# A change to a kernel

A Trainium2 kernel in raw Bass. Each change is traced through the code before it is run; then its result is given, and at the end why.

## The inputs

From the reference program:

~~~python
kernel_name = 'mk_flamingo_gated_d2_seqx_r4_5f97be'
~~~

The reference program's inputs, by name, type and shape:

~~~text
x: float32 [1, 2048, 256]
ctx_2048: float32 [1, 1601, 512]
mask_BxS2_if0: int32 [1, 1601]
g_xattn: float32 [2]
g_ffn: float32 [2]
L0_xattn_W_in: float32 [256, 256]
L0_xattn_b_in: float32 [256]
L0_xattn_g_res: float32 [256]
L0_xattn_g_init: float32 [512]
L0_ffn_base_w: float32 [256, 256]
L0_ffn_base_b: float32 [256]
L0_ffn_lora_A: float32 [256, 8]
L0_ffn_lora_B: float32 [8, 8, 256]
L0_ffn_router_w: float32 [8, 256]
L0_ffn_router_b: float32 [8]
L1_xattn_w_qkv: float32 [768, 256]
L1_xattn_w_proj: float32 [256, 256]
L1_xattn_b_proj: float32 [256]
L1_ffn_expert_weights: float32 [2048, 2]
L1_ffn_expert_indices: int32 [2048, 2]
L1_ffn_w1_A: float32 [512, 256]
L1_ffn_w1_B: float32 [512, 1024]
L1_ffn_w2_A: float32 [512, 1024]
L1_ffn_w2_B: float32 [512, 256]
~~~

## The kernel

This version passes the check below. Parts that the changes do not touch are left out, as marked.

~~~python
import math
from contextlib import ExitStack
import numpy as np
import concourse.bass as bass
from concourse import mybir
F32 = mybir.dt.float32
BF16 = mybir.dt.bfloat16
I32 = mybir.dt.int32
U32 = mybir.dt.uint32
ALU = mybir.AluOpType
ACT = mybir.ActivationFunctionType
AX = mybir.AxisListType.X
P = 128
T, C = 2048, 256
CC = C // P
NT = T // P
U = 4
NC = 1601
CT = -(-NC // P)
TAIL = NC - (CT - 1) * P
HEADS, D = 16, 16
G = 4
NG = HEADS // G
QB = 512
NQ = T // QB
KEYS = T + NC
KT = NT + CT
KPAD = KT * P
CH = 512
NCH = -(-KEYS // CH)
SLOTS = 6
K_RUNS = ((0, 3), (0, 2), (0, 1))
Q_RUNS = ((0, 3), (1, 2), (2, 1))
K_LOADS, Q_LOADS = len(K_RUNS), SLOTS
SR = SLOTS * D
E, RK, FF = 8, 64, 1024
NF = FF // P
NP = E // 2
R8 = 8
LN_EPS = 1e-5
PR = 3
C_ID, C_TRI, C_ONE, C_L0, C_L1, C_EC = 0, P, 2 * P, 3 * P, 4 * P, 5 * P
C_ALL = C_EC + NP
def width(c):
    return min(CH, KEYS - c * CH)
def rows(kt):
    return P if kt < KT - 1 else TAIL
def build(nc, a, out):
# ... lines 49 to 51 left out
    qd = nc.dram_tensor("q_parts", (3 * D, HEADS, T), BF16)
    kd = nc.dram_tensor("k_parts", (3 * D, HEADS, KPAD), BF16)
    depool = nc.dram_tensor("depool", (CT * P, C), F32)
    ctx = ExitStack()
    with ctx:
        def sb(name, shape, dtype=F32, stack=ctx):
            return stack.enter_context(nc.sbuf_tensor(name, shape, dtype))
        def sem(name):
            return ctx.enter_context(nc.semaphore(name))
        sc_ps = [ctx.enter_context(nc.psum_tensor(f"sc_ps{i}", [P, 2, 512], F32)) for i in range(2)]
        pv_ps = ctx.enter_context(nc.psum_tensor("pv_ps", [P, 512], F32))
        mx_ps = [ctx.enter_context(nc.psum_tensor(f"mx_ps{i}", [P, 512], F32)) for i in range(3)]
# ... lines 64 to 66 left out
        X = sb("X", [P, NT, C])
# ... lines 68 to 71 left out
        gates = sb("gates", [P, 4])
        gates_in = sb("gates_in", [P, 4])
        bn = sb("bn", [P, U, 6])
# ... lines 75 to 79 left out
        xs = [sb(f"xs{u}", [P, C]) for u in range(U)]
        hT = [sb(f"hT{u}", [P, CC, P]) for u in range(U)]
        tmp = [sb(f"tmp{u}", [P, C]) for u in range(U)]
        mvu = sb("mvu", [P, U, 2])
        xnew = [sb(f"xnew{u}", [P, C]) for u in range(U)]
        w_pr = sb("w_pr", [P, CC, C])
        b_pr = sb("b_pr", [P, C])
        attn = sb("attn", [P, NT, C])
        values = ExitStack()
        V = sb("V", [P, KT, C], F32, values)
# ... lines 90 to 92 left out
        tanh_done, sq_done = sem("tanh_done"), sem("sq_done")
        sqrt_in, sqrt_out = sem("sqrt_in"), sem("sqrt_out")
        cum_in, cum_mm, hot_ready, cnt_mm, cum2_in, cum2_mm, plug_ready = (sem(n) for n in (
            "cum_in", "cum_mm", "hot_ready", "cnt_mm", "cum2_in", "cum2_mm", "plug_ready"))
        u_ready, dep_mm, dep_ev, dep_out, gathered = (sem(n) for n in ("u_ready", "dep_mm", "dep_ev", "dep_out", "gathered"))
        ck_tr, ck_p0, ck_r1, ck_p1, ck_p2 = (sem(n) for n in ("ck_tr", "ck_p0", "ck_r1", "ck_p1", "ck_p2"))
        ck_out = sem("ck_out")
        ph = {}
        for n in "abce":
            for s in ("xs_ready", "xT_mm", "hT_ready", "out_mm"):
                ph[n, s] = sem(f"{n}_{s}")
        lg_ready, ex_ready, m64_ready, m64_tr, m64_ev, lora_mm = (sem(n) for n in (
            "lg_ready", "ex_ready", "m64_ready", "m64_tr", "m64_ev", "lora_mm"))
        c_p0, c_r1, c_p1, c_p2 = (sem(n) for n in ("c_p0", "c_r1", "c_p1", "c_p2"))
        qk_out = [sem(f"qk_out{b}") for b in range(NT // U)]
        km_in = [sem(f"km_in{c}") for c in range(NCH)]
        kx_in = [sem(f"kx_in{c}") for c in range(NCH)]
        q_in = [sem(f"q_in{i}") for i in range(NQ)]
        fill_done, vg_ready, qk_mm, exp_done, pv_mm, mx_mm, mx_red = (sem(n) for n in (
            "fill_done", "vg_ready", "qk_mm", "exp_done", "pv_mm", "mx_mm", "mx_red"))
        mst_ready, mrow_mm, mrow_ready, m_in, oT_ready, oT_tr, norm_done = (sem(n) for n in (
            "mst_ready", "mrow_mm", "mrow_ready", "m_in", "oT_ready", "oT_tr", "norm_done"))
        moe_w_in, tok_in, f_xs, f_tr, f_hT, s1_mm, u_ev, s2_mm, gelu_done, s3_mm, z_ready, y_mm, y_done, y_out = (
            sem(n) for n in ("moe_w_in", "tok_in", "f_xs", "f_tr", "f_hT", "s1_mm", "u_ev", "s2_mm",
# ... lines 117 to 147 left out
        gate = [sb(f"gate{u}", [P, R8], BF16, early) for u in range(U)]
# ... lines 149 to 151 left out
        PB = sb("PB", [P, 3, 4, T], BF16, later)
        CP = sb("CP", [P, 3, CC, CT * P], BF16, later)
        GB = sb("GB", [P, NT, C], F32, later)
# ... lines 155 to 157 left out
        CK = sb("CK", [P, CT, C], F32, early)
        UU = sb("UU", [P, CT, C], F32, early)
        sb("to_PB_end", [P, 3 * 4 * T // 2 - T - 2 * CT * C], F32, early)
        HOT = sb("HOT", [P, CT, T], BF16, early)
        early.close()
        att = ExitStack()
        KX = sb("KX", [P, G, KEYS], BF16, att)
        Vg = sb("Vg", [P, KT, G, 2 * D], F32, att)
        PX = [sb(f"PX{i}", [P, G, QB], F32, att) for i in range(PR)]
# ... lines 167 to 173 left out
        KM = sb("KM", [P, G, KEYS], BF16, att)
        QS = [sb(f"QS{i}", [P, G, QB], BF16, att) for i in range(NQ)]
# ... lines 176 to 185 left out
        XT = sb("XT", [P, CC, T], F32, moe)
        UT = sb("UT", [P, NP, QB], F32, moe)
        GE = [sb(f"GE{i}", [P, 2, QB], F32, moe) for i in range(2)]
        CB = sb("CB", [P, NP, QB], F32, moe)
        CB1 = sb("CB1", [P, QB], F32, moe)
        Z = sb("Z", [P, NP, QB], F32, moe)
# ... lines 192 to 194 left out
        def step_of(kt, i):
            if kt >= PR:
                return KT * i + kt - PR
            return KT * (i - 1) + max(k for k in range(KT) if k % PR == kt % PR)
        M_OPS = 4 * G * NCH
        FIRST = T // CH
        NARROW = NCH - 1
        M_ORDER = [(c, q) for c in [*range(FIRST, NARROW), *range(FIRST)] for q in range(4 * G)]
        for q in range(4 * G):
            M_ORDER.insert(8 + 7 * q, (NARROW, q))
        M_FREE = [M_ORDER.index((c, 4 * G - 1)) + 1 for c in range(NCH)]
        LEAD = 4
        def m_ops(kt):
            at = range(M_OPS * (kt + LEAD) // KT, M_OPS * (kt + 1 + LEAD) // KT)
            return [(1 + n // M_OPS, n % M_OPS) for n in at]
        NEGATE = KT - LEAD
        TURN = NEGATE + 1
# ... lines 212 to 218 left out
        def ring_bank(use):
            return mx_ps[ring_at[use] % 3]
        def taken(g, last_use):
            kind, qb, kt, k = last_use
            i = g * NQ + qb
            known = isinstance(g, int)
            if kind == "m":
                ahead, n = m_ops(kt)[k]
                if known and not 0 <= i + ahead < NG * NQ:
                    return None
                return mx_red, (i + ahead) * M_OPS + n + 1
            if kind == "out":
                return None if known and i < 1 else (norm_done, i)
            return None if known and not 0 <= i + 1 < NG * NQ else (mrow_ready, i + 2)
        def wait_ring(pe, g, use):
            at = ring_at[use] - 3
            while at > -len(ring):
                before = ring[at]
                got = before and taken(g if at >= 0 else g - 1, before)
                if got:
                    pe.wait_ge(*got)
                    return
                at -= 3
        XT_AT = [6, 12, 18, 24]
        DEP_PIECES = [slice(0, 5), slice(5, 9), slice(9, CT)]
        N_W = 11
        TOKB = [slice(4 * i, 4 * i + 4) for i in range(NQ)]
        BODIES = NT // U
        def all_parts_out(eng):
            for done in qk_out:
                eng.wait_ge(done, 16 * 6)
        LOOPED = BODIES - 2
        def tile(i, u, ahead):
            t = i * U + u + ahead
            if isinstance(i, int) and not 0 <= t < NT:
                return None
            return t, (u + ahead) % U
        def run_slots(eng, slot, enter=None, leave=None, mark=None):
            for u in range(-2, U):
                slot(-1, u)
            if mark:
                mark()
            with eng.Fori(0, LOOPED) as i:
                if enter:
                    enter(i)
                for u in range(U):
                    slot(i, u)
            if leave:
                leave()
            for i in range(LOOPED, BODIES):
                for u in range(U):
                    slot(i, u)
        @block.sync
        def _(sp):
# ... lines 273 to 289 left out
            def parts_out(i):
                sp.wait_ge(c_p2, i * U + U)
                tok = slice(i * QB, i * QB + QB)
                for s in range(3):
                    sp.dma_start(kd[D * s:D * s + D].rearrange("(c d) h t -> (d h) c t", c=CC)[:, :, tok], PB[:, s, CC:2 * CC, tok]).then_inc(qk_out[i], 16)
                    sp.dma_start(qd[D * s:D * s + D].rearrange("(c d) h t -> (d h) c t", c=CC)[:, :, tok], PB[:, s, 0:CC, tok]).then_inc(qk_out[i], 16)
            def load_q(g, qb):
                at = 0
                for part, n in Q_RUNS:
                    for _ in range(n):
                        src = qd[D * part:D * part + D, bass.ds(g * G, G), qb * QB:(qb + 1) * QB]
                        sp.dma_start(QS[qb][at:at + D, :, :], src).then_inc(q_in[qb], 16)
                        at += D
            def load_k(dst, done, g, c):
                cols = slice(c * CH, c * CH + width(c))
                at = 0
                for part, n in K_RUNS:
                    src = kd[D * part:D * (part + n), bass.ds(g * G, G), cols]
                    sp.dma_start(dst[at:at + n * D, :, cols], src).then_inc(done[c], 16)
                    at += n * D
            def load_m(j):
                sp.wait_ge(mrow_ready, j + 1)
                sp.dma_start(QS[(j if isinstance(j, int) else 0) % NQ][SR:SR + 3, :, :], mrow[:, :]).then_inc(m_in, 16)
# ... lines 313 to 329 left out
            def group(g, last):
                for qb in range(NQ):
                    i = g * NQ + qb
                    sp.wait_ge(qk_mm, i * 2 * KT + 1)
                    if not last or qb + 2 < NQ:
                        load_q(g + (qb + 2) // NQ, (qb + 2) % NQ)
                    if last and qb == NQ - 1:
                        continue
                    if qb == NQ - 2 and not last:
                        for c in sorted(range(NCH), key=lambda c: max(M_FREE[c], M_FREE[0])):
                            sp.wait_ge(mx_mm, (i + 1) * M_OPS + max(M_FREE[c], M_FREE[0]))
                            load_k(KM, km_in, g + 1, c)
                    if qb == NQ - 1:
                        for c in range(NCH - 2):
                            sp.wait_ge(qk_mm, i * 2 * KT + 2 * 4 * (c + 1))
                            load_k(KX, kx_in, g + 1, c)
                    sp.wait_ge(mrow_ready, i + 2)
                    sp.dma_start(QS[(qb + 1) % NQ][SR:SR + 3, :, :], mrow[:, :]).then_inc(m_in, 16)
                    if qb == NQ - 1:
                        for c in range(NCH - 2, NCH):
                            sp.wait_ge(qk_mm, i * 2 * KT + min(2 * 4 * (c + 1), 2 * KT))
                            load_k(KX, kx_in, g + 1, c)
# ... lines 352 to 354 left out
            group(NG - 1, True)
            sp.wait_ge(norm_done, NG * NQ)
            sp.dma_start(w1a[:, :, :], a["w1a"].rearrange("(c p) n -> p c n", p=P)).then_inc(moe_w_in, 16)
            for e in range(E):
# ... lines 359 to 389 left out
            def copy_v(g, c):
                n = min(4, KT - 4 * c)
                r = P if 4 * c + n < KT else TAIL
                src = V[0:r, 4 * c:4 * c + n, bass.ds(g * G * D, G * D)].rearrange("p k (h d) -> p k h d", h=G)
                pool.tensor_copy(Vg[0:r, 4 * c:4 * c + n, :, 0:D], src).then_inc(vg_ready, 1)
# ... lines 395 to 401 left out
        def _(act):
            act.dma_start(gates_in[:, 0:4], a["gates"].to_broadcast([P, 4])).then_inc(weights_in, 16)
            act.dma_start(w_in[:, :, :], a["w_in"].rearrange("(c p) n -> p c n", p=P)).then_inc(weights_in, 16)
            act.dma_start(w_b0[:, :, :], a["w_b0"].rearrange("(c p) n -> p c n", p=P)).then_inc(weights_in, 16)
            act.dma_start(w_lb[:, :], a["w_lb"]).then_inc(weights_in, 16)
            act.dma_start(b_in[:, :], a["b_in"].to_broadcast([P, C])).then_inc(weights_in, 16)
            act.dma_start(b_b0[:, :], a["b_b0"].to_broadcast([P, C])).then_inc(weights_in, 16)
            act.dma_start(b_pr[:, :], a["b_pr"].to_broadcast([P, C])).then_inc(weights_in, 16)
            act.dma_start(b_rt[:, :], a["b_rt"].to_broadcast([P, R8])).then_inc(weights_in, 16)
            act.dma_start(g_ini[:, :], a["g_ini"].to_broadcast([P, C])).then_inc(weights_in, 16)
            act.dma_start(g_res[:, :], a["g_res"]).then_inc(weights_in, 16)
            act.dma_start(bn[:, 0, :], a["consts"][:, 0:6]).then_inc(weights_in, 16)
            act.wait_ge(weights_in, 16 * N_W)
            act.activation(gates[:, :], gates_in[:, :], ACT.Tanh).then_inc(tanh_done, 1)
            act.wait_ge(ck_in, 32)
            for j in range(CT):
                act.activation(sq_junk[:, :], CK[:, j, :], ACT.Square, accum_out=ss[:, j:j + 1]).then_inc(sq_done, 1)
                act.wait_ge(sq_done, j + 1)
            def sqrt(dst, src, n):
                act.wait_ge(sqrt_in, n)
                act.activation(dst, src, ACT.Sqrt).then_inc(sqrt_out, 1)
            sqrt(crt[:, :], crs[:, :], 1)
            for k in range(2 * 4):
                blk, c = divmod(k, CC)
                n = min(4, CT - 4 * blk) * P
                cols = slice(blk * QB, blk * QB + n)
                act.wait_ge(ck_tr, k + 1)
                act.activation(CP[:, 0, c, cols], tr_bank[k % 4][:, 0:n], ACT.Copy).then_inc(ck_p0, 1)
                act.wait_ge(ck_r1, k + 1)
                act.activation(CP[:, 1, c, cols], rest[k % 4][:, 0:n], ACT.Copy).then_inc(ck_p1, 1)
            sqrt(lns[:, :], lnv[:, :], 2)
            sqrt(lns[:, :], lnv[:, :], 3)
            def slot_a(i, u):
                if at := tile(i, u, 4):
                    act.wait_ge(ph["a", "xT_mm"], at[0] + 1)
                    for c in range(CC):
                        ins = act.activation(hT[at[1]][:, c, :], tr_bank[at[1]][:, c * P:(c + 1) * P], ACT.Copy, scale=g_res[:, c:c + 1])
                    ins.then_inc(ph["a", "hT_ready"], 1)
            run_slots(act, slot_a)
            def copy_hT(n, at):
                if at:
                    t, u = at
                    act.wait_ge(ph[n, "xT_mm"], t + 1)
                    act.activation(hT[u][:, :, :].rearrange("p c t -> p (c t)"), tr_bank[u][:, 0:C], ACT.Copy).then_inc(ph[n, "hT_ready"], 1)
            sqrt(lns[:, :], lnv[:, :], 4)
            def slot_b(i, u):
                if at := tile(i, u, 3):
                    t, w = at
                    act.wait_ge(lg_ready, t + 1)
                    act.activation(ex[w][:, :], lg[w][:, :], ACT.Exp, accum_out=esum[w][:, :]).then_inc(ex_ready, 1)
                if at := tile(i, u, 2):
                    t, w = at
                    act.wait_ge(m64_tr, t + 1)
                    act.activation(m64T[w][:, :], tr_bank[w][0:RK, C:C + P], ACT.Copy, scale=2.0).then_inc(m64_ev, 1)
                copy_hT("b", tile(i, u, 5))
            run_slots(act, slot_b)
            sqrt(lns[:, :], lnv[:, :], 5)
            def slot_c(i, u):
                if at := tile(i, u, 1):
                    t, w = at
                    act.wait_ge(ph["c", "out_mm"], t + 1)
                    act.activation(PB[:, 0, :, bass.ds(t * P, P)], out_bank[w].rearrange("p (k t) -> p k t", k=4), ACT.Copy).then_inc(c_p0, 1)
                if at := tile(i, u, 0):
                    t, w = at
                    act.wait_ge(c_r1, t + 1)
                    act.activation(PB[:, 1, :, bass.ds(t * P, P)], rest[w][:, :].rearrange("p (k t) -> p k t", k=4), ACT.Copy).then_inc(c_p1, 1)
                copy_hT("c", tile(i, u, 3))
            run_slots(act, slot_c)
            all_parts_out(act)
            act.wait_ge(ck_out, 16 * 3)
            act.wait_ge(c_p2, NT)
            act.sem_inc(exp_done, EXP0)
            def keep_turned(j, qb):
                act.wait_ge(mrow_mm, j + 1)
                if not (isinstance(j, int) and j == 0):
                    act.wait_ge(m_in, 16 * j)
                act.activation(mrow[:, :], ring_bank(("turn", qb, TURN, 0))[0:3 * G, :], ACT.Copy).then_inc(mrow_ready, 1)
            def evacuate(i):
                act.wait_ge(pv_mm, PV0 + KT * (i + 1))
                if not (isinstance(i, int) and i == 0):
                    act.wait_ge(oT_tr, i)
                act.activation(oT[:, :], pv_ps[:, :], ACT.Copy).then_inc(oT_ready, 1)
            def group_exps(g):
                for qb in range(NQ):
                    i = g * NQ + qb
                    known = isinstance(g, int)
                    for kt in range(KT):
                        r = rows(kt)
                        if kt == TURN + 1 and not (known and i + 1 >= NG * NQ):
                            keep_turned(i + 1, qb)
                        for p in range(2):
                            if p == 0:
                                act.wait_ge(pv_mm, PV0 + step_of(kt, i) + 1)
                            act.wait_ge(qk_mm, i * 2 * KT + 2 * kt + p + 1)
                            act.activation(PX[kt % PR][0:r, 2 * p:2 * p + 2, :], sc_ps[p][0:r, :, :], ACT.Exp,
                                           scale=D ** -0.5).then_inc(exp_done, 1)
                        if kt == 0 and not (known and i == 0):
                            evacuate(i - 1)
            keep_turned(0, NQ - 1)
            group_exps(0)
            with act.Fori(1, NG - 1) as g:
                group_exps(g)
            group_exps(NG - 1)
            evacuate(NG * NQ - 1)
            run_slots(act, lambda i, u: copy_hT("e", tile(i, u, 4)))
            sqrt(lns[:, :], lnv[:, :], 6)
            def keep_xT(b, u):
                act.wait_ge(f_tr, b * 4 + u + 1)
                act.activation(XT[:, :, bass.ds(b * QB + u * P, P)], mx_ps[u % 2][:, 0:C].rearrange("p (c t) -> p c t", c=CC),
                               ACT.Copy).then_inc(f_hT, 1)
            def token_block(b, last):
                for p in range(NP):
                    act.wait_ge(s1_mm, b * NP + p + 1)
                    act.activation(UT[:, p, :], mx_ps[p % 2][:, :], ACT.Copy).then_inc(u_ev, 1)
                for n in range(NP * NF):
                    act.wait_ge(s2_mm, b * (NP * NF) + n + 1)
                    act.activation(GE[n % 2][:, :, :], sc_ps[n % 2][:, :, :], ACT.Gelu).then_inc(gelu_done, 1)
                    if n in XT_AT and not last:
                        keep_xT(b + 1, XT_AT.index(n))
            for u in range(4):
# ... lines 522 to 526 left out
        def _(v):
            cnt = [0]
            base = [0]
            def steps(ins):
                cnt[0] += 1
                ins.then_inc(dve, 1)
                return cnt[0]
            def after(n):
                v.wait_ge(dve, base[0] + n)
            def link(ins):
                after(steps(ins))
            def enter(i, per):
                base[0] = fixed[0] + i * per
                cnt[0] = 0
            def leave(n, per):
                assert cnt[0] == per, (cnt[0], per)
                fixed[0] += n * per
                base[0], cnt[0] = fixed[0], 0
            def mark():
                fixed[0] = base[0] + cnt[0]
# ... lines 547 to 558 left out
            for j in range(CT):
                v.tensor_scalar(HOT[:, j, :], iota[:, :], bidx[:, j:j + 1], None, ALU.is_equal).then_inc(hot_ready, 1)
            v.wait_ge(cnt_mm, 1)
            v.tensor_scalar(bnd[:, :], tr_bank[1][:, 0:NT], 1.0, None, ALU.min).then_inc(cum2_in, 1)
            v.wait_ge(cum2_mm, 1)
            link(v.tensor_tensor_scan(off2[:, :], ones[:, 0:NT], tr_bank[2][:, NT:2 * NT], 0.0, ALU.mult, ALU.add))
# ... lines 565 to 578 left out
            link(v.scalar_tensor_tensor(out=crs[:, :], in0=crt[:, :], scalar=float(C), in1=ss[:, :], op0=ALU.mult, op1=ALU.add))
            v.tensor_scalar(crs[:, :], crs[:, :], 1.0 / (2 * C), 1e-5, ALU.mult, ALU.add).then_inc(sqrt_in, 1)
            v.wait_ge(sqrt_out, 1)
            link(v.reciprocal(crs[:, :], crt[:, :]))
            link(v.tensor_scalar(crs[:, :], crs[:, :], u_scale, None, ALU.mult))
            v.wait_ge(weights_in, 16 * N_W)
            for j in range(CT):
                v.scalar_tensor_tensor(out=UU[:, j, :], in0=CK[:, j, :], scalar=crs[:, j:j + 1], in1=g_ini[:, :],
                                       op0=ALU.mult, op1=ALU.mult).then_inc(u_ready, 1)
            for j in range(CT):
                v.wait_ge(dep_mm, min(j + 2, CT))
                v.tensor_tensor(out=UU[:, j, :].rearrange("p (h d) -> p d h", h=HEADS),
                                in0=out_bank[j % 4][:, 0:C].rearrange("p (d h) -> p d h", h=HEADS),
                                in1=b_in[:, :].rearrange("p (h d) -> p d h", h=HEADS), op=ALU.add).then_inc(dep_ev, 1)
            for k in range(2 * 4):
                blk, c = divmod(k, CC)
# ... lines 595 to 600 left out
            def update(fresh, stats, n, bias, gate, beside, source, ahead):
                beside = iter(beside)
                def between():
                    for step in beside:
                        step()
                        return
                if stats:
                    ts, us = stats
                    n_stats = steps(v.bn_stats(bn[:, us, :], xnew[us][:, :]))
                between()
                if fresh:
                    tf, uf = fresh
                    v.wait_ge(lora_mm if n == "b" else ph[n, "out_mm"], tf + 1)
                    n_sum = steps(v.tensor_tensor(out=tmp[uf][:, :], in0=out_bank[uf][:, 0:C], in1=bias(tf), op=ALU.add))
                between()
                if stats:
                    after(n_stats)
                    steps(v.tensor_scalar(X[:, ts, :], xnew[us][:, :], 1.0, None, ALU.mult))
                    n_aggr = steps(v.bn_aggr(mvu[:, us, :], bn[:, us, :]))
                between()
                if fresh:
                    after(n_sum)
                    n_new = steps(v.scalar_tensor_tensor(out=xnew[uf][:, :], in0=tmp[uf][:, :], scalar=gates[:, gate:gate + 1],
                                                         in1=X[:, tf, :], op0=ALU.mult, op1=ALU.add))
                between()
                if stats:
                    after(n_aggr)
                    steps(v.tensor_scalar(mv[:, ts, :], mvu[:, us, :], 1.0, None, ALU.mult))
                for step in beside:
                    step()
                source(ahead)
                if fresh:
                    after(n_new)
            def layernorm_scale(n):
                v.tensor_scalar(lnv[:, :], mv[:, :, 1], 1.0, LN_EPS, ALU.mult, ALU.add).then_inc(sqrt_in, 1)
                v.wait_ge(sqrt_out, n)
                link(v.reciprocal(rstd[:, :], lns[:, :]))
            def normalise(at, scale, done):
                if not at:
                    return
                t, u = at
                v.tensor_scalar(xs[u][:, :], X[:, t, :], mv[:, t, 0:1], scale[:, bass.ds(t, 1)],
                                ALU.subtract, ALU.mult).then_inc(done, 1)
            v.wait_ge(x_in, 16)
            mark()
            for t in range(NT):
                steps(v.bn_stats(bn[:, t % U, :], X[:, t, :]))
                if t:
                    after(cnt[0] - 1)
                    steps(v.bn_aggr(mv[:, t - 1, :], bn[:, (t - 1) % U, :]))
            after(cnt[0])
            link(v.bn_aggr(mv[:, NT - 1, :], bn[:, (NT - 1) % U, :]))
            layernorm_scale(2)
            link(v.tensor_tensor(out=rstd2[:, :], in0=rstd[:, :], in1=rstd[:, :], op=ALU.mult))
            link(v.tensor_tensor(out=rstd2[:, :], in0=rstd2[:, :], in1=mv[:, :, 1], op=ALU.mult))
            v.tensor_scalar(lnv[:, :], rstd2[:, :], 1.0, 1e-5, ALU.mult, ALU.add).then_inc(sqrt_in, 1)
            v.wait_ge(sqrt_out, 3)
            link(v.reciprocal(rstd2[:, :], lns[:, :]))
            link(v.tensor_tensor(out=rstd[:, :], in0=rstd[:, :], in1=rstd2[:, :], op=ALU.mult))
            v.wait_ge(tanh_done, 1)
            def slots(slot, per):
                run_slots(v, slot, lambda i: enter(i, per * U), lambda: leave(LOOPED, per * U), mark)
                after(cnt[0])
                mark()
            def linear_slots(n, source, bias, gate, ready=lambda: None):
                def slot(i, u):
                    fresh, stats = tile(i, u, 1), tile(i, u, 0)
                    if fresh and not stats:
                        ready()
                    update(fresh, stats, n, bias, gate, [], source, tile(i, u, 5))
                slots(slot, 6)
            linear_slots("a", lambda at: normalise(at, rstd, ph["a", "xs_ready"]), lambda t: GB[:, t, :], 0,
                         lambda: v.wait_ge(gathered, 16 * NT))
            layernorm_scale(4)
            def slot_b(i, u):
                beside = []
                at3, at2 = tile(i, u, 3), tile(i, u, 2)
                number = {}
                if at3:
                    t3, w3 = at3
                    def logits():
                        v.wait_ge(ph["b", "out_mm"], t3 + 1)
                        number["lg"] = steps(v.tensor_tensor(out=lg[w3][:, :], in0=out_bank[w3][:, C:C + R8], in1=b_rt[:, :], op=ALU.add))
                    def logits_max():
                        after(number["lg"])
                        number["max"] = steps(v.reduce_max(lmx[w3][:, :], lg[w3][:, :], AX))
                    def logits_less_max():
                        after(number["max"])
                        v.tensor_scalar(lg[w3][:, :], lg[w3][:, :], lmx[w3][:, :], None, ALU.subtract).then_inc(lg_ready, 1)
                if at2:
                    t2, w2 = at2
                    def one_over_sum():
                        v.wait_ge(ex_ready, t2 + 1)
                        number["rcp"] = steps(v.reciprocal(esum[w2][:, :], esum[w2][:, :]))
                    def gate_weights():
                        after(number["rcp"])
                        number["gate"] = steps(v.tensor_scalar(gate[w2][:, :], ex[w2][:, :], esum[w2][:, :], None, ALU.mult))
                    def gated_rows():
                        after(number["gate"])
                        v.tensor_tensor(out=m64[w2][:, 0:R8, :],
                                        in0=out_bank[w2][:, C + R8:C + 2 * R8].unsqueeze(1).to_broadcast([P, R8, R8]),
                                        in1=gate[w2][:, :].unsqueeze(2).to_broadcast([P, R8, R8]), op=ALU.mult).then_inc(m64_ready, 1)
                if at2:
                    one_over_sum()
                if at3:
                    logits()
                if at2:
                    gate_weights()
                    beside.append(gated_rows)
                if at3:
                    beside += [logits_max, logits_less_max]
                update(tile(i, u, 1), tile(i, u, 0), "b", lambda t: b_b0[:, :], 1, beside,
                       lambda at: normalise(at, rstd, ph["b", "xs_ready"]), tile(i, u, 6))
            slots(slot_b, 10)
            layernorm_scale(5)
            def slot_c(i, u):
                if at := tile(i, u, 0):
                    t, w = at
                    v.wait_ge(c_p0, t + 1)
                    v.tensor_tensor(out=rest[w][:, :].rearrange("p (k t) -> p k t", k=4),
                                    in0=out_bank[w].rearrange("p (k t) -> p k t", k=4), in1=PB[:, 0, :, bass.ds(t * P, P)],
                                    op=ALU.subtract).then_inc(c_r1, 1)
                    link(v.tensor_copy(V[:, t, :], tr_bank[w][:, C:2 * C]))
                    v.wait_ge(c_p1, t + 1)
                    v.tensor_tensor(out=PB[:, 2, :, bass.ds(t * P, P)], in0=rest[w][:, :].rearrange("p (k t) -> p k t", k=4),
                                    in1=PB[:, 1, :, bass.ds(t * P, P)], op=ALU.subtract).then_inc(c_p2, 1)
                normalise(tile(i, u, 4), rstd, ph["c", "xs_ready"])
            slots(slot_c, 1)
            v.wait_ge(ck_out, 16 * 3)
            def maxima(g, qb, kt, part=slice(0, None)):
                for k, (ahead, n) in list(enumerate(m_ops(kt)))[part]:
                    if isinstance(g, int) and not 0 <= g * NQ + qb + ahead < NG * NQ:
                        continue
                    c, q = M_ORDER[n]
                    v.wait_ge(mx_mm, (g * NQ + qb + ahead) * M_OPS + n + 1)
                    v.reduce_max(mp[:, q, c:c + 1], ring_bank(("m", qb, kt, k))[:, 0:width(c)], AX).then_inc(mx_red, 1)
            def negated_maxima(j):
                at = [0]
                def first():
                    v.wait_ge(mx_red, (j + 1) * M_OPS)
                    link(v.reduce_max(mm[:, :, :].rearrange("p t h -> p (t h)"), mp[:, :, :], AX))
                def part_0():
                    at[0] = steps(v.tensor_scalar(mst[:, :, 0, :], mm[:, :, :], -1.0, None, ALU.mult))
                def what_is_left():
                    after(at[0])
                    at[0] = steps(v.scalar_tensor_tensor(out=mr[:, :, :], in0=mm[:, :, :], scalar=-1.0, in1=mst[:, :, 0, :],
                                                         op0=ALU.mult, op1=ALU.subtract))
                def part_1():
                    after(at[0])
                    at[0] = steps(v.tensor_copy(mst[:, :, 1, :], mr[:, :, :]))
                def part_2():
                    after(at[0])
                    v.tensor_tensor(out=mst[:, :, 2, :], in0=mr[:, :, :], in1=mst[:, :, 1, :], op=ALU.subtract).then_inc(mst_ready, 1)
                return [first, part_0, what_is_left, part_1, part_2]
            def normalise_out(g, qb, bank):
                i = g * NQ + qb
                v.wait_ge(oT_tr, i + 1)
                ps = bank[:, :].rearrange("p (t h d) -> p t h d", t=4, h=G)
                link(v.reciprocal(rcp[:, :, :], ps[:, :, :, D]))
                v.tensor_tensor(out=attn[:, TOKB[qb], bass.ds(g * G * D, G * D)].rearrange("p t (h d) -> p t h d", h=G),
                                in0=ps[:, :, :, 0:D], in1=rcp[:, :, :].unsqueeze(3).to_broadcast([P, 4, G, D]),
                                op=ALU.mult).then_inc(norm_done, 1)
            def group(g, blocks=range(NQ), kts=range(KT), exps=True):
                for qb in blocks:
                    i = g * NQ + qb
                    known = isinstance(g, int)
                    follows = not (known and i + 1 >= NG * NQ)
                    behind = exps and not (known and i == 0)
                    for kt in kts:
                        if kt == 3 and behind:
                            normalise_out(g - (qb == 0), (qb - 1) % NQ, ring_bank(("out", qb, 2, 0)))
                        chain = negated_maxima(i + 1) if kt == NEGATE and follows else []
                        for k in range(len(m_ops(kt))):
                            if chain:
                                chain.pop(0)()
                            maxima(g, qb, kt, slice(k, k + 1))
                        for step in chain:
                            step()
# ... lines 779 to 782 left out
            mark()
            per = 5 * NQ
            with v.Fori(1, NG - 1) as g:
                enter(g - 1, per)
                group(g)
            leave(NG - 2, per)
            group(NG - 1)
            normalise_out(NG - 1, NQ - 1, mx_ps[0])
            v.wait_ge(norm_done, NG * NQ)
            def take_attn(at):
                if at:
                    v.tensor_copy(xs[at[1]][:, :], attn[:, at[0], :]).then_inc(ph["e", "xs_ready"], 1)
            linear_slots("e", take_attn, lambda t: b_pr[:, :], 2)
            layernorm_scale(6)
            for u in range(4):
                normalise((u, u), rstd, f_xs)
            v.sem_inc(y_done, Y0)
            v.wait_ge(tok_in, 64)
            mark()
            def token_block(b, last):
                tok = bass.ds(b * QB, QB)
                for p in range(NP):
                    v.scalar_tensor_tensor(out=CB[:, p, :], in0=idx[:, 0, tok], scalar=ecol[:, p:p + 1], in1=wts[:, 0, tok],
                                           op0=ALU.is_equal, op1=ALU.mult)
                    link(v.scalar_tensor_tensor(out=CB1[:, :], in0=idx[:, 1, tok], scalar=ecol[:, p:p + 1], in1=wts[:, 1, tok],
                                                op0=ALU.is_equal, op1=ALU.mult))
# ... lines 809 to 813 left out
                for p in range(NP):
                    v.wait_ge(s3_mm, b * (NP * NF) + (p + 1) * NF)
                    v.tensor_tensor(out=Z[:, p, :], in0=(pv_ps, tr_ps)[p % 2][:, :], in1=CB[:, p, :], op=ALU.mult).then_inc(z_ready, 1)
                for u in range(4):
                    t = b * 4 + u
                    v.wait_ge(y_mm, t + 1)
                    v.scalar_tensor_tensor(out=X[:, t, :], in0=out_bank[u][:, 0:C], scalar=gates[:, 3:4],
                                           in1=X[:, t, :], op0=ALU.mult, op1=ALU.add).then_inc(y_done, 1)
            with v.Fori(0, NQ - 1) as b:
                enter(b, 2 * NP)
# ... lines 824 to 827 left out
        def _(pe):
            def mm2(o, l, r, start=True, stop=True):
                return pe.matmul(o, l, r, start=start, stop=stop)
# ... lines 831 to 862 left out
            def turn(n, at):
                if at:
                    t, u = at
                    pe.wait_ge(ph[n, "xs_ready"], t + 1)
                    for c in range(CC):
                        ins = pe.transpose(tr_bank[u][:, c * P:(c + 1) * P], xs[u][:, c * P:(c + 1) * P], ident)
                    ins.then_inc(ph[n, "xT_mm"], 1)
            def project(n, at, w, stop=True):
                t, u = at
                pe.wait_ge(ph[n, "hT_ready"], t + 1)
                for c in range(CC):
                    ins = mm2(out_bank[u][:, 0:C], hT[u][:, c, :], w[:, c, 0:C], c == 0, stop and c == CC - 1)
                return ins
            def linear_slot(n, w):
                def slot(i, u):
                    turn(n, tile(i, u, 4))
                    if at := tile(i, u, 3):
                        project(n, at, w).then_inc(ph[n, "out_mm"], 1)
                return slot
            pe.wait_ge(weights_in, 16 * N_W)
            run_slots(pe, linear_slot("a", w_in))
            def base_and_router(at):
                if at:
                    t, u = at
                    pe.wait_ge(ph["b", "hT_ready"], t + 1)
                    for c in range(CC):
                        mm2(out_bank[u][:, C:C + 2 * R8], hT[u][:, c, :], w_b0[:, c, C:C + 2 * R8], c == 0, c == CC - 1)
                    project("b", at, w_b0, stop=False).then_inc(ph["b", "out_mm"], 1)
            def slot_b(i, u):
                at = tile(i, u, 2)
                if at:
                    t, w = at
                    pe.wait_ge(m64_ready, t + 1)
                    pe.transpose(tr_bank[w][:, C:C + P], m64[w][:, :, :].rearrange("p e r -> p (e r)"), ident).then_inc(m64_tr, 1)
                turn("b", tile(i, u, 5))
                base_and_router(tile(i, u, 4))
                if at:
                    pe.wait_ge(m64_ev, t + 1)
                    mm2(out_bank[w][:, 0:C], m64T[w][:, :], w_lb[:, :], False, True).then_inc(lora_mm, 1)
            run_slots(pe, slot_b)
            def slot_c(i, u):
                turn("c", tile(i, u, 3))
                if at := tile(i, u, 2):
                    t, w = at
                    pe.wait_ge(ph["c", "hT_ready"], t + 1)
                    for c in range(CC):
                        mm2(tr_bank[w][:, C:2 * C], hT[w][:, c, :], w_qkv[:, c, 2 * C:3 * C], c == 0, c == CC - 1)
                    for k in range(4):
                        for c in range(CC):
                            ins = mm2(out_bank[w][:, k * P:(k + 1) * P], w_qkv[:, c, k * P:(k + 1) * P], hT[w][:, c, :],
                                      c == 0, c == CC - 1)
                    ins.then_inc(ph["c", "out_mm"], 1)
            pe.wait_ge(late_w_in, 32)
            run_slots(pe, slot_c)
# ... lines 917 to 932 left out
            def turn_maxima(g, qb):
                pe.wait_ge(mst_ready, g * NQ + qb + 2)
                use = ("turn", qb, TURN, 0)
                wait_ring(pe, g, use)
                for t in range(4):
                    ins = pe.matmul(ring_bank(use)[0:3 * G, t * P:(t + 1) * P], mst[:, t, :, :].rearrange("p r h -> p (r h)"), ident_b[:, :],
                                    start=True, stop=True)
                ins.then_inc(mrow_mm, 1)
            def scores(g, qb, kt, p):
                i = g * NQ + qb
                r = rows(kt)
                if qb == 0 and p == 0 and kt % 4 == 0:
                    pe.wait_ge(kx_in[kt // 4], 16 * K_LOADS * (g + 1))
                pe.wait_ge(exp_done, i * 2 * KT + 2 * kt + p - 1 + EXP0)
                for h in (2 * p, 2 * p + 1):
                    ins = pe.matmul(sc_ps[p][0:r, h % 2, :], KX[0:SR + 3, h, kt * P:kt * P + r], QS[qb][0:SR + 3, h, :],
                                    start=True, stop=True)
                ins.then_inc(qk_mm, 1)
            def weigh(g, qb, kt):
                i = g * NQ + qb
                r = rows(kt)
                if qb == 0 and kt % 4 == 0:
                    pe.wait_ge(vg_ready, g * NCH + kt // 4 + 1)
                pe.wait_ge(exp_done, i * 2 * KT + 2 * kt + 2 + EXP0)
                for h in range(G):
                    ins = pe.matmul(pv_ps[32 * h:32 * h + 32, :], Vg[0:r, kt, h, :], PX[kt % PR][0:r, h, :],
                                    start=kt == 0, stop=kt == KT - 1)
                ins.then_inc(pv_mm, 1)
            def turn_out(i, bank):
                pe.wait_ge(oT_ready, i + 1)
                for t in range(4):
                    ins = pe.transpose(bank[:, t * P:(t + 1) * P], oT[:, t * P:(t + 1) * P], ident)
                ins.then_inc(oT_tr, 1)
# ... lines 966 to 972 left out
            def group(g):
                for qb in range(NQ):
                    i = g * NQ + qb
                    known = isinstance(g, int)
                    follows = not (known and i + 1 >= NG * NQ)
                    behind = not (known and i == 0)
                    pe.wait_ge(m_in, 16 * (i + 1))
                    for kt in range(KT):
                        scores(g, qb, kt, 0)
                        maxima(g, qb, kt, slice(0, 1))
                        scores(g, qb, kt, 1)
                        maxima(g, qb, kt, slice(1, 3))
                        if kt:
                            if kt == 1 and behind:
                                pe.wait_ge(oT_ready, i)
                            weigh(g, qb, kt - 1)
                        elif behind:
                            weigh(g - (qb == 0), (qb - 1) % NQ, KT - 1)
                        maxima(g, qb, kt, slice(3, None))
                        if kt == 2 and behind:
                            wait_ring(pe, g, ("out", qb, 2, 0))
                            turn_out(i - 1, ring_bank(("out", qb, 2, 0)))
                        if kt == TURN and follows:
                            turn_maxima(g, qb)
# ... lines 997 to 1000 left out
            weigh(NG - 1, NQ - 1, KT - 1)
            pe.wait_ge(mx_red, NG * NQ * M_OPS)
            pe.wait_ge(mrow_ready, NG * NQ)
            pe.wait_ge(norm_done, NG * NQ - 1)
            turn_out(NG * NQ - 1, mx_ps[0])
            pe.wait_ge(norm_done, NG * NQ)
            run_slots(pe, linear_slot("e", w_pr))
            def turn_tokens(b, u):
                t = b * 4 + u
                pe.wait_ge(f_xs, t + 1)
                if u >= 2:
                    pe.wait_ge(f_hT, t - 1)
                for c in range(CC):
                    ins = pe.transpose(mx_ps[u % 2][:, c * P:(c + 1) * P], xs[u][:, c * P:(c + 1) * P], ident)
                ins.then_inc(f_tr, 1)
# ... lines 1016 to 1023 left out
                def up(p, f):
                    n = p * NF + f
                    if f == 0:
                        pe.wait_ge(u_ev, b * NP + p + 1)
                    if n == 0:
                        pe.wait_ge(y_done, b * 4 + Y0)
                    if n >= 2:
                        pe.wait_ge(gelu_done, b * (NP * NF) + n - 1)
                    for e in range(2):
                        ins = mm2(sc_ps[f % 2][:, e, :], w1b[:, 2 * p + e, f * P:(f + 1) * P], UT[:, p, :])
                    ins.then_inc(s2_mm, 1)
                def down(p, f):
                    n = p * NF + f
                    if f == 0 and p >= 2:
                        pe.wait_ge(z_ready, b * NP + p - 1)
                    pe.wait_ge(gelu_done, b * (NP * NF) + n + 1)
                    for e in range(2):
                        ins = mm2((pv_ps, tr_ps)[p % 2][RK * e:RK * e + RK, :], w2a[:, f, 2 * p + e, :], GE[f % 2][:, e, :], f == 0, f == NF - 1)
                    ins.then_inc(s3_mm, 1)
# ... lines 1043 to 1073 left out
def kernel(**inputs):
# ... lines 1075 to 1084 left out
    def by_dim(w):
        return w.reshape(-1, HEADS, D).transpose(0, 2, 1).reshape(-1, C)
# ... lines 1087 to 1101 left out
    for name, arr in arrays.items():
        arr = np.ascontiguousarray(arr)
        feeds["in_" + name] = arr
        aps[name] = nc.dram_tensor("in_" + name, arr.shape, _mybir.dt.from_np(arr.dtype), kind="ExternalInput").ap()
    out = nc.dram_tensor("out_0", (T, C), _mybir.dt.float32, kind="ExternalOutput").ap()
# ... lines 1107 to 1110 left out
~~~

## The check

Each version is built for the chip and then run in the instruction-level simulator with its race detector on. The run must end, and the outputs must be finite and agree with the reference within bounds. A version can fail by a data race, a semaphore race, a deadlock, NaN or inf, wrong values, a read of memory that it has not written, or a refusal by the build. The simulator fills memory that was never written with NaN and refuses most reads of bytes that still belong to an earlier tile.

## Change 1, to the kernel above

~~~diff
--- before.py
+++ after.py
@@ -99,7 +99,7 @@
         ck_out = sem("ck_out")
         ph = {}
         for n in "abce":
-            for s in ("xs_ready", "xT_mm", "hT_ready", "out_mm"):
+            for s in ("xs_ready", "xT_mm", "hT_ready", "out_mm", "x_new", "x_kept"):
                 ph[n, s] = sem(f"{n}_{s}")
         lg_ready, ex_ready, m64_ready, m64_tr, m64_ev, lora_mm = (sem(n) for n in (
             "lg_ready", "ex_ready", "m64_ready", "m64_tr", "m64_ev", "lora_mm"))
@@ -431,12 +431,19 @@
                 act.activation(CP[:, 1, c, cols], rest[k % 4][:, 0:n], ACT.Copy).then_inc(ck_p1, 1)
             sqrt(lns[:, :], lnv[:, :], 2)
             sqrt(lns[:, :], lnv[:, :], 3)
+            def keep_x(n, at):
+                if at:
+                    t, u = at
+                    act.wait_ge(ph[n, "x_new"], t + 1)
+                    act.activation(X[:, t, :], xnew[u][:, :], ACT.Copy).then_inc(ph[n, "x_kept"], 1)
             def slot_a(i, u):
                 if at := tile(i, u, 4):
                     act.wait_ge(ph["a", "xT_mm"], at[0] + 1)
                     for c in range(CC):
                         ins = act.activation(hT[at[1]][:, c, :], tr_bank[at[1]][:, c * P:(c + 1) * P], ACT.Copy, scale=g_res[:, c:c + 1])
                     ins.then_inc(ph["a", "hT_ready"], 1)
+                keep_x("a", tile(i, u, 0))
+            act.sem_inc(ph["a", "x_kept"], U)
             run_slots(act, slot_a)
             def copy_hT(n, at):
                 if at:
@@ -454,6 +461,8 @@
                     act.wait_ge(m64_tr, t + 1)
                     act.activation(m64T[w][:, :], tr_bank[w][0:RK, C:C + P], ACT.Copy, scale=2.0).then_inc(m64_ev, 1)
                 copy_hT("b", tile(i, u, 5))
+                keep_x("b", tile(i, u, 0))
+            act.sem_inc(ph["b", "x_kept"], U)
             run_slots(act, slot_b)
             sqrt(lns[:, :], lnv[:, :], 5)
             def slot_c(i, u):
@@ -503,7 +512,15 @@
                 group_exps(g)
             group_exps(NG - 1)
             evacuate(NG * NQ - 1)
-            run_slots(act, lambda i, u: copy_hT("e", tile(i, u, 4)))
+            act.sem_inc(ph["e", "x_kept"], U)
+            act.wait_ge(norm_done, NG * NQ)
+            def slot_e(i, u):
+                copy_hT("e", tile(i, u, 4))
+                if at := tile(i, u, 5):
+                    t, w = at
+                    act.activation(xs[w][:, :], attn[:, t, :], ACT.Copy).then_inc(ph["e", "xs_ready"], 1)
+                keep_x("e", tile(i, u, 0))
+            run_slots(act, slot_e)
             sqrt(lns[:, :], lnv[:, :], 6)
             def keep_xT(b, u):
                 act.wait_ge(f_tr, b * 4 + u + 1)
@@ -613,15 +630,15 @@
                     v.wait_ge(lora_mm if n == "b" else ph[n, "out_mm"], tf + 1)
                     n_sum = steps(v.tensor_tensor(out=tmp[uf][:, :], in0=out_bank[uf][:, 0:C], in1=bias(tf), op=ALU.add))
                 between()
-                if stats:
-                    after(n_stats)
-                    steps(v.tensor_scalar(X[:, ts, :], xnew[us][:, :], 1.0, None, ALU.mult))
-                    n_aggr = steps(v.bn_aggr(mvu[:, us, :], bn[:, us, :]))
-                between()
                 if fresh:
                     after(n_sum)
-                    n_new = steps(v.scalar_tensor_tensor(out=xnew[uf][:, :], in0=tmp[uf][:, :], scalar=gates[:, gate:gate + 1],
-                                                         in1=X[:, tf, :], op0=ALU.mult, op1=ALU.add))
+                    v.wait_ge(ph[n, "x_kept"], tf + 1)
+                    v.scalar_tensor_tensor(out=xnew[uf][:, :], in0=tmp[uf][:, :], scalar=gates[:, gate:gate + 1],
+                                           in1=X[:, tf, :], op0=ALU.mult, op1=ALU.add).then_inc(ph[n, "x_new"], 1)
+                if stats:
+                    if not fresh:
+                        after(n_stats)
+                    n_aggr = steps(v.bn_aggr(mvu[:, us, :], bn[:, us, :]))
                 between()
                 if stats:
                     after(n_aggr)
@@ -630,7 +647,7 @@
                     step()
                 source(ahead)
                 if fresh:
-                    after(n_new)
+                    v.wait_ge(ph[n, "x_new"], tf + 1)
             def layernorm_scale(n):
                 v.tensor_scalar(lnv[:, :], mv[:, :, 1], 1.0, LN_EPS, ALU.mult, ALU.add).then_inc(sqrt_in, 1)
                 v.wait_ge(sqrt_out, n)
@@ -658,17 +675,19 @@
             link(v.reciprocal(rstd2[:, :], lns[:, :]))
             link(v.tensor_tensor(out=rstd[:, :], in0=rstd[:, :], in1=rstd2[:, :], op=ALU.mult))
             v.wait_ge(tanh_done, 1)
-            def slots(slot, per):
+            def slots(slot, per, n=None):
                 run_slots(v, slot, lambda i: enter(i, per * U), lambda: leave(LOOPED, per * U), mark)
                 after(cnt[0])
                 mark()
+                if n:
+                    v.wait_ge(ph[n, "x_kept"], NT + U)
             def linear_slots(n, source, bias, gate, ready=lambda: None):
                 def slot(i, u):
                     fresh, stats = tile(i, u, 1), tile(i, u, 0)
                     if fresh and not stats:
                         ready()
                     update(fresh, stats, n, bias, gate, [], source, tile(i, u, 5))
-                slots(slot, 6)
+                slots(slot, 4, n)
             linear_slots("a", lambda at: normalise(at, rstd, ph["a", "xs_ready"]), lambda t: GB[:, t, :], 0,
                          lambda: v.wait_ge(gathered, 16 * NT))
             layernorm_scale(4)
@@ -711,7 +730,7 @@
                     beside += [logits_max, logits_less_max]
                 update(tile(i, u, 1), tile(i, u, 0), "b", lambda t: b_b0[:, :], 1, beside,
                        lambda at: normalise(at, rstd, ph["b", "xs_ready"]), tile(i, u, 6))
-            slots(slot_b, 10)
+            slots(slot_b, 8, "b")
             layernorm_scale(5)
             def slot_c(i, u):
                 if at := tile(i, u, 0):
@@ -789,10 +808,7 @@
             group(NG - 1)
             normalise_out(NG - 1, NQ - 1, mx_ps[0])
             v.wait_ge(norm_done, NG * NQ)
-            def take_attn(at):
-                if at:
-                    v.tensor_copy(xs[at[1]][:, :], attn[:, at[0], :]).then_inc(ph["e", "xs_ready"], 1)
-            linear_slots("e", take_attn, lambda t: b_pr[:, :], 2)
+            linear_slots("e", lambda at: None, lambda t: b_pr[:, :], 2)
             layernorm_scale(6)
             for u in range(4):
                 normalise((u, u), rstd, f_xs)
~~~

### Trace

1. The hunks, in order.
 - Names: semaphores `x_new` and `x_kept` for each of phases a, b, c, e.
 - ACT phase a: `keep_x` writes `X[:, t, :]` from `xnew[u]`; `x_kept` is preset by U.
 - ACT phase b: the same `keep_x` and preset.
 - ACT phase e: preset, a wait on `norm_done`, then `slot_e` does `copy_hT`, the copy `attn` to `xs`, and `keep_x`.
 - DVE `update`: the X copy goes; the `xnew` write moves ahead of `bn_aggr`, waits `x_kept`, and increments `x_new` instead of `dve`.
 - DVE end of slot: the wait is on `x_new`.
 - DVE `slots`: a final wait of `NT + U`; step counts 6 to 4 and 10 to 8.
 - DVE phase e: `take_attn` goes, so `xs_ready` now comes from ACT.

2. Are there enough semaphores? The change adds 8. The printed names come to a little over a hundred (NCH is 8, so `km_in` and `kx_in` take 16), against 256 on the core. This closes.

3. Do the step counts fit? A linear slot with both parts counts `bn_stats`, the `tmp` sum, `bn_aggr` and the `mv` copy: 4. Phase b adds `one_over_sum`, `logits`, `gate_weights` and `logits_max`: 8. Both match `slots(slot, 4, n)` and `slots(slot_b, 8, "b")`, so the assert in `leave` holds. `between()` now runs three times and `beside` holds at most three entries; the closing `for step in beside` takes any rest.

4. Is `xnew` safe between the engines? Number slots s = 4i + u, from -6 to 15. DVE writes tile s+1. For tile 0 it waits for `x_kept` 1, met by the preset 4. For tile 4 it waits for 5, so the preset plus `keep_x` of tile 0, the last ACT reader of `xnew[0]`. For tile 15 it waits for 16, so tile 11 is kept. The preset and the activations are all on ACT, and the preset comes first. DVE's own `bn_stats` on the old contents finished behind an earlier `after`. ACT reads only after `act.wait_ge(ph[n, "x_new"], t + 1)`. This closes.

5. Does dropping `after(n_stats)` with `fresh` leave `bn_aggr` early? The sum is a later step than the statistics, and `after(n_sum)` stands before `bn_aggr`. When only `stats` remains, slot 15, `if not fresh: after(n_stats)` is there. `tmp` is read by the `xnew` instruction, and the slot ends with `v.wait_ge(ph[n, "x_new"], tf + 1)`, which also covers the next slot's read of `xnew`. This closes.

6. Is X safe? In slot s, ACT writes X of tile s, whose DVE read for `xnew` raised `x_new`. In phase a DVE normalises X of tile s+5, another slice. Before the next phase DVE waits for 20, which is 4 presets and 16 copies. Readers after that see all of X. This closes.

7. Can phases a and b lock? DVE slot s waits for ACT's keep of tile s-3, issued in ACT slot s-3. ACT slot s waits for `x_new` of tile s, made in DVE slot s-1. In phase b, ACT's `lg_ready` for tile s+3 comes from DVE slot s, and DVE's `ex_ready` for tile s+2 needs ACT slot s-1. ACT slot s-1 needs at most DVE slot s-1. No cycle appears.

8. Phase e: are the new operands ready? All of `attn` is written under `norm_done`, and ACT waits for 16 = `NG * NQ`. The last `normalise_out` needs `oT_tr`, which needs `evacuate(NG * NQ - 1)`, and that precedes the new wait. The activation is SBUF to SBUF in fp32, which ScalarE may do. No deadlock.

9. May ACT overwrite `xs[w]` in phase e? Tile t is copied in slot t-5, behind `copy_hT` of tile t-1, which waits for `xT_mm` t. PE matmuls complete in program order, so the transposes of tile t-4 have read `xs[t % 4]`. In slot -4, ACT waits for the transposes of tile 0, fed in slot -5. This closes.

10. What did the removed `take_attn` order besides `xs`? In the old code, DVE issued it in slot s for tile s+5, after `after(n_sum)` for tile s+1. So `xs_ready` of tile t also said that DVE had read `out_bank[t % 4]` for tile t-4. PE's `project` of tile t writes that same bank: `mm2(out_bank[u][:, 0:C], ...)`. Does a replacement exist?

 PE's waits in phase e are only `xs_ready` and `hT_ready`, both now raised by ACT. Take tile 4. `project` runs in PE slot 1, after `turn` of tile 5. It needs:
 - `hT_ready` 5, from ACT slot 0, where `copy_hT` of tile 4 comes first;
 - `xs_ready` 6, from ACT slot 0, the copy of tile 5, which comes second.

 `keep_x` of tile 0 comes third in that slot, and the slot before it has tile -1, so none. ACT reaches both increments without one wait on DVE's work in phase e. DVE meanwhile waits for `out_mm` 1 and reads `out_bank[0][:, 0:C]` into `tmp[0]`. Nothing makes PE's write for tile 4 wait for that read.

11. Do later trips close it through `keep_x`? For tile 9, `hT_ready` 10 and `xs_ready` 11 come from ACT slot 5. The last `keep_x` before them is in slot 4, waiting for `x_new` 5, tile 4. The reader of `out_bank[1]` is the sum of tile 5, one tile later. For tile 15 the increments are in ACT slot 11 and the last keep is tile 10, while the reader of bank 3 is tile 11. The gap is one tile on every trip. `x_kept` holds DVE back, not PE.

12. Is the access really shared? Both sides index `out_bank` modulo 4 over columns 0 to 255. The Trainium skill, in its page on PSUM, says that engines are independent on a bank and that a TensorE write beside a VectorE read of the same bank and quadrant raises a collision without arbitration. PE's issue order says nothing of DVE's completion.

13. Do phases a and b share the fault? In a, `normalise` still raises `xs_ready` from DVE after the sum of tile t-4. In b the same holds for tile t-5, and PE slot t-4 also waits for `m64_ready` of tile t-2, raised in DVE slot t-4, after the slot in which tile t-4 was read. Both close, so e is the first place.

14. Forecast. Timing may often put DVE's short read before PE's write, so values could come out right, but no semaphore chain orders them, on any tile from 4 to 15. A race detector should report the `out_bank` read in phase e against the matmul four tiles later. The `lines left out` hold the bank definitions, but the modulo-4 reuse is printed. No deadlock, semaphore race or count fault was found before it. The expected result is a data race.

Verdict before the run: it fails with a data race (chance of passing: 7 in 100).

### Result

The version failed with a data race.

~~~text
PsumBankConflict: PSUM bank conflict (core 0): PE WRITE(sc_ps0) and the earlier DVE READ(sc_ps0) both use PSUM bank 0, partitions 0-31, and nothing orders them: the earlier instruction is DVE instruction #2655 and engine PE is only synchronized with DVE instructions through #2654.
Prior Instruction I-9894 : DVE TensorTensor wait:S[e_out_mm]>=1 out=[dt.float32@tmp0_set:[[256, 128], [1, 256]]] in=[dt.float32@sc_ps0_set:[[1024, 128], [1, 256]], dt.float32@b_pr_set:[[256, 128], [1, 256]]] op=AluOpType.add  update:S[dve]++1
Current Instruction I-19893 :  PE Matmult wait:S[e_hT_ready]>=R[PE_tmp_19877] out=[dt.float32@sc_ps0_set:[[1024, 128], [1, 256]]] in=[dt.float32@w_pr_set:[[512, 128], [1, 256]], dt.float32@hT0_set:[[256, 128], [1, 128]]] start_tensor_calc=True stop_tensor_calc=False tile_size=(128, 128) tile_position=(0, 0) 
~~~

## Trying a fix

Steps 10 and 11 found this fault. DVE #2655, waiting for e_out_mm>=1, reads tile 0 from out_bank[0] in sc_ps0; PE's I-19893, waiting on e_hT_ready, writes tile 4 there. The repair can order the read of tile t-4 before hT_ready of tile t.

~~~diff
--- before.py
+++ after.py
@@ -516,9 +516,9 @@
             act.wait_ge(norm_done, NG * NQ)
             def slot_e(i, u):
+                keep_x("e", tile(i, u, 0))
                 copy_hT("e", tile(i, u, 4))
                 if at := tile(i, u, 5):
                     t, w = at
                     act.activation(xs[w][:, :], attn[:, t, :], ACT.Copy).then_inc(ph["e", "xs_ready"], 1)
-                keep_x("e", tile(i, u, 0))
             run_slots(act, slot_e)
             sqrt(lns[:, :], lnv[:, :], 6)
~~~

In ACT slot s, keep_x now waits for x_new of tile s before copy_hT raises hT_ready of tile s+4, so PE's project follows DVE's read of the same bank. The risk is a lock: x_new of tile s needs PE's out_mm of tile s, whose xs_ready and hT_ready come from ACT slot s-4, and x_kept from tile s-4. No cycle results and no count changes. A later hidden conflict in left-out lines remains possible. Chance of passing: 91 in 100.

The patched version passed the check.

The pass confirms that the one moved line orders DVE's read before PE's write, without a lock in the simulator; the patched version was not run on a chip. It cures the fault. One detail of the text before the run is false: `xs_ready` of tile s comes from ACT slot s-5. What comes from slot s-4 is `hT_ready` of tile s and `xs_ready` of tile s+1, for which PE waits in `turn` just before it projects tile s. Both slots lie before slot s, so there is still no cycle. The price is more order: ACT's `hT` and `xs` copies of slot s now wait for `xnew` of tile s. Another place would be PE's `project`, with a wait for `x_new` of tile t-4.

## Why change 1 failed

Deciding rule, from the skill page on PSUM and the run's message: PE and DVE need an order on one bank and quadrant, whatever the timing. Before the change `take_attn` raised `xs_ready` on DVE behind `after(n_sum)`, and that protected the read.

A chip is exposed too: the PSUM page gives error 1004 for overlapping access, with no arbitration. Whether the two overlap in time there is not run.

The trace in hindsight. Steps 10 and 11 decided it: the removed `take_attn` had also carried the `out_bank` read, and the chain through `keep_x` was one tile short.

Step 11 is false in one detail: "For tile 15 the increments are in ACT slot 11". Only `hT_ready` 16 is raised there. There is no `xs_ready` 17, because tile 16 does not exist. The last keep is still tile 10, so its conclusion stands. Step 12 also words the PSUM page wrongly: the page does not call engines independent on a bank, but says that two engines must not access the same bank and quadrant at once. The collision that the step draws from it is right.

The pass of the patched version supports the closures on `xnew`, X, step counts and deadlock. The mapping of `out_bank` to PSUM was left out; the message shows bank 0 of `sc_ps0` for index 0.

To carry over. When the instruction that raises a semaphore moves to another engine, list what the old engine had finished before that increment, and check for each reused buffer or PSUM bank, the last tile included, that the new chain still carries its last read.
